# A change to a kernel

A Trainium2 kernel in raw Bass. Each change is traced through the code before it is run; then its result is given, and at the end why.

## The inputs

The reference program's inputs, by name, type and shape:

~~~text
x: float32 [625, 768]
src: int32 [20625]
dst: int32 [20625]
L0_gnn_W: float32 [768, 768]
L0_gnn_b: float32 [768]
L0_ffn_norm1_w: float32 [768]
L0_ffn_norm3_w: float32 [768]
L0_ffn_gate_w: float32 [8, 768]
L0_ffn_w1: float32 [8, 1024, 768]
L0_ffn_b1: float32 [8, 1024]
L0_ffn_w2: float32 [8, 768, 1024]
L0_ffn_b2: float32 [8, 768]
L0_ffn_w3: float32 [8, 1024, 768]
L0_ffn_b3: float32 [8, 1024]
L0_ffn_fc1_w: float32 [2048, 768]
L0_ffn_fc1_b: float32 [2048]
L0_ffn_fc2_w: float32 [768, 2048]
L0_ffn_fc2_b: float32 [768]
L1_gnn_W_fc: float32 [64, 64]
L1_gnn_attn_l: float32 [12, 64]
L1_gnn_attn_r: float32 [12, 64]
L1_gnn_W_res: float32 [64, 64]
L1_ffn_norm_w: float32 [768]
L1_ffn_router_w: float32 [8, 768]
L1_ffn_gate_w: float32 [8, 1536, 768]
L1_ffn_up_w: float32 [8, 1536, 768]
L1_ffn_down_w: float32 [8, 768, 1536]
~~~

## The kernel

This version passes the check below. Parts that the changes do not touch are left out, as marked.

~~~python
import concourse.bass as bass
from concourse import mybir
from contextlib import ExitStack
import struct
F32 = mybir.dt.float32
F16 = mybir.dt.float16
BF16 = mybir.dt.bfloat16
I32 = mybir.dt.int32
ALU = mybir.AluOpType
ACT = mybir.ActivationFunctionType
AX = mybir.AxisListType
T, D, H = 625, 768, 12
HD = D // H
# ... lines 14 to 16 left out
P, NT = 125, 5
# ... lines 18 to 26 left out
NPMAX = NE + (2 * T - NE) // B
# ... lines 28 to 31 left out
WS = 64.0
NEG = -1e30
BANK = 512
# ... lines 35 to 39 left out
class Phase:
    def __init__(self, sem, name, ic, gated, bias, n, rows):
# ... lines 42 to 44 left out
        self.cols = self.wide + (2 if bias else 0)
# ... lines 46 to 58 left out
        self.yv = sem(f"{name}_sums_out1")
        self.yt = sem(f"{name}_out_transposed")
        self.yr = sem(f"{name}_out_rows")
        self.stored = sem(f"{name}_out_stored")
        self.yfree = sem(f"{name}_out_free")
def bass_gnn_moe_stack(nc, x, src, dst, gnn_w, vecs, gate0, gate1, units0, units_s, units1,
                       bias_out, w_heads, attn_lr, out):
    ctx = ExitStack()
    with ctx:
        def sb(name, shape, dt=F32):
            return ctx.enter_context(nc.sbuf_tensor(name, shape, dt))
        def sem(name):
            return ctx.enter_context(nc.semaphore(name))
# ... lines 72 to 77 stand in the diff
        xf = sb("xf", [P, NT, D])
        big = sb("big", [128, 7500])
        ext = sb("ext", [128, 6500])
        logs = sb("logs", [P, NT, T])
        mask = sb("mask", [P, NT, T], BF16)
        raw01 = sb("raw01", [128, 2, 3 * D + 2])
        wh = sb("wh", [128, RING, 3 * D], F16)
        wl = sb("wl", [128, RING, 3 * D], F16)
        ident = sb("ident", [128, 128])
        ones = sb("ones", [128, 128])
        tri = sb("tri", [P, P])
        vec = sb("vec", [P, 2, D])
        gates = sb("gates", [128, 2, KC, NE])
# ... lines 91 to 111 left out
        cmbT = sb("cmbT", [NE + 1, T])
        cols = sb("cols", [P, 12, NT])
        a12 = sb("a12", [P, 2, NT, H])
        branch = sb("branch", [P, 2, NT, H])
        region = lambda t, a, n: t[:, a:a + n]
        tD = region(big, 0, KC * T).rearrange("p (c n) -> p c n", c=KC)
        CT = big[0:P, 3750:3750 + NT * T].rearrange("p (t n) -> p t n", t=NT)
        absent = wl[0:P, :, :].rearrange("p a n -> p (a n)").bitcast(F32)[:, 0:NT * T]\
            .rearrange("p (t n) -> p t n", t=NT)
        xrows = region(big, 0, 2 * D).rearrange("p (t d) -> p t d", t=2)
        yrows = region(big, 1536, 2 * D).rearrange("p (t d) -> p t d", t=2)
        xTh = region(big, 3072, 768).bitcast(F16).rearrange("p (c n) -> p c n", c=KC)
        xTl = region(big, 3840, 768).bitcast(F16).rearrange("p (c n) -> p c n", c=KC)
        sbuf = region(big, 4608, 512).rearrange("p (s n) -> p s n", s=2)
        tbuf = region(big, 5120, 512).rearrange("p (s n) -> p s n", s=2)
        hh = region(big, 5632, 256).bitcast(F16).rearrange("p (s n) -> p s n", s=2)
        hl = region(big, 5888, 256).bitcast(F16).rearrange("p (s n) -> p s n", s=2)
        bsm = region(big, 6144, 8).rearrange("p (s n) -> p s n", s=RING)
        wg = region(ext, 0, KC * D).rearrange("p (c n) -> p c n", c=KC)
        vst = [(wh if t < 3 else wl)[0:P, :, :].rearrange("p a n -> p (a n)")
               [:, (t % 3) * H * 256:(t % 3 + 1) * H * 256].rearrange("p (h c e) -> p h c e", h=H, c=4)
               for t in range(NT)]
        sides = region(big, 3840, 1875).bitcast(F16).rearrange("p (s q n) -> p s q n", s=3, q=2)
        outT = region(big, 5715, T)
        outn = big[0:P, 6340:6340 + NT * HD].rearrange("p (t e) -> p t e", t=NT)
        pT = ext[0:P, 0:6250].bitcast(F16).rearrange("p (s q k n) -> p s q k n", s=2, q=2, k=NT)
        ident16 = sb("ident16", [128, 128], F16)
        both = sb("both", [128, HD])
        raw32 = raw01[0:P, :, :].rearrange("p a n -> p (a n)")
        wl32 = wl[:, :, :].rearrange("p a n -> p (a n)").bitcast(F32)
        wh32 = wh[:, :, :].rearrange("p a n -> p (a n)").bitcast(F32)
        hot = wl32[:, 0:EU * (TP + TH) // 2].bitcast(F16).rearrange("p (s n) -> p s n", s=EU)
        hot2 = wl32[:, 0:EU * (TP + TH) // 2].rearrange("p (s n) -> p s n", s=EU)
        low_v = wl32[0:P, 2400:2400 + NT * TH].rearrange("p (t n) -> p t n", t=NT)
# ... lines 146 to 152 stand in the diff
        wpairT = wl32[:, 3548:3676]
        attn = raw32[0:2 * H, 7 * T:7 * T + 128]
        attnT = wl32[:, 3676:3700]
        pick = ext[0:H, 2000:2000 + H * P].rearrange("p (h n) -> p h n", h=H)
# ... lines 157 to 164 stand in the diff
        iota16 = sb("iota16", [P, TP], F16)
        ps = ctx.enter_context(nc.psum_tensor("ps", [128, 8 * BANK], F32))
        def bank(b, n=1):
            return ps[:, b * BANK:(b + n) * BANK]
        def tiles5(two_banks, parts):
# ... lines 170 to 178 stand in the diff
            return v.unsqueeze(2).to_broadcast([P, H, 2, HD])
        def count_banks(g):
            at = (g + 1) % 2 * 4
            b = bank(at, 4)[0:P, :].rearrange("p (t n) -> p t n", t=4)
            return b[:, :, 0:TH], b[:, 0:2, TH:TH + TQ]
        def score_bank(m, n0=0, n1=T):
            at = (0, 1, 0, 0, 1)[m % 5] * 1024
            return ps[0:P, at + n0:at + n1]
        def side_bank(s, t=None):
            v = bank(2, 2).bitcast(F16)[:, s * NT * 128:(s + 1) * NT * 128].rearrange("p (t n) -> p t n", t=NT)
            return v[:, :, 0:P] if t is None else v[:, t, 0:P]
        def yT(ph):
            return region(big, 6152, KC * ph.n).rearrange("p (c n) -> p c n", c=KC)
        def y_bank(b, n, ph):
            return bank(b, n).rearrange("p (c n) -> p c n", c=2 * n)[:, :, 0:ph.n]
# ... lines 194 to 248 left out
        s_gat = [sem(f"s_gat{t}") for t in range(NT)]
        s_ys = sem("s_ys")
        s_joined = sem("s_joined")
        s_add = sem("s_add")
        s_wl = sem("s_wl")
        s_fold = sem("s_fold")
        s_ft = sem("s_ft")
        s_ftv = sem("s_ftv")
        s_fta = sem("s_fta")
        s_a12 = sem("s_a12")
        s_arow = sem("s_arow")
        s_gm = sem("s_gm")
        s_gseq = sem("s_gseq")
# ... lines 262 to 268 stand in the diff
        s_ge = sem("s_ge")
        s_gpv = sem("s_gpv")
        s_gz = sem("s_gz")
        s_grec = sem("s_grec")
        s_gout = sem("s_gout")
        s_gadd = sem("s_gadd")
        s_done = sem("s_done")
        s_tpa = sem("s_tpa")
        s_cm = sem("s_cm")
        ph_s = Phase(sem, "shared", IS // 128, False, True, GS, x_shared)
        ph_0 = Phase(sem, "layer0", I0 // 128, True, True, B, x_slots)
        ph_1 = Phase(sem, "layer1", I1 // 128, True, False, B, x_slots)
        units = {id(ph_s): units_s, id(ph_0): units0, id(ph_1): units1}
        outs = {id(ph_s): y_shared, id(ph_0): y_slots, id(ph_1): y_slots}
        block = ctx.enter_context(nc.Block())
# ... lines 284 to 292 left out
        def ffn_sync(sp, ph, n_pass, routed):
            def expert(i):
                if not routed:
                    return 0
                return sp.value_load(tabi[0:1, 0:1, bass.ds(i, 1)].rearrange("p a n -> p (a n)"),
                                     min_val=0, max_val=NE - 1)
            def load(i, e, u):
                g = i * ph.ic + u
                sp.wait_ge(ph.hi, g + 1)
                sp.wait_ge(ph.lo, g + 1)
                w = units[id(ph)]
                unit = w[bass.ds(e, 1), u, :, :].rearrange("a p n -> p (a n)") if routed else w[u, :, :]
                sp.dma_start(raw[u % RING][:, 0:ph.cols], unit).then_inc(ph.raw[u % RING], 16)
            with sp.Fori(0, n_pass) as i:
# ... lines 307 to 334 left out
        def ffn_scalar(act, ph, n_pass):
            half = ph.n // 2
            def high(i, u):
# ... lines 338 to 340 left out
                if ph.bias:
                    nc.scalar.activation(bsm[:, u % RING, 0:1], raw[u % RING][:, ph.wide:ph.wide + 1], ACT.Copy)
                nc.scalar.activation(wh[:, u % RING, 0:ph.wide], raw[u % RING][:, 0:ph.wide], ACT.Copy,
                                     scale=WS).then_inc(ph.hi, 1)
            def x_high(i):
                for k in range(3):
                    act.wait_ge(ph.xt, i * 3 + k + 1)
                    src_ = bank(6 + k % 2).rearrange("p (c n) -> p c n", c=2)[:, :, 0:ph.n]
                    nc.scalar.activation(xTh[:, 2 * k:2 * k + 2, 0:ph.n], src_, ACT.Copy).then_inc(ph.xhi, 1)
            def rows_out(i, r):
                act.wait_ge(ph.yt, i * 3 + r + 1)
                act.wait_ge(ph.yfree, i + 1)
                nc.scalar.activation(yrows.rearrange("p t d -> p (t d)")[0:half, r * BANK:(r + 1) * BANK],
                                     bank(3)[0:half, :], ACT.Copy).then_inc(ph.yr, 1)
# ... lines 355 to 357 left out
            with act.Fori(0, n_pass) as i:
                for u in range(ph.ic):
# ... lines 360 to 367 left out
                    a = bank(4 + u % 2)[:, 0:ph.n]
                    nc.scalar.activation(sbuf[:, u % 2, 0:ph.n], a, ACT.Silu, bias=bias,
                                         scale=1.0 / WS).then_inc(ph.silu, 1)
# ... lines 371 to 375 left out
                nc.scalar.activation(yT(ph)[:, 0:4, :], y_bank(0, 2, ph), ACT.Copy,
                                     scale=1.0 / WS).then_inc(ph.ya, 1)
            for r in range(3):
                rows_out(n_pass, r)
        def ffn_vector(dve, ph, n_pass):
            def low(i, u):
# ... lines 382 to 386 left out
                nc.vector.scalar_tensor_tensor(
                    out=wl[:, u % RING, 0:ph.wide], in0=raw[u % RING][:, 0:ph.wide], scalar=WS,
                    in1=wh[:, u % RING, 0:ph.wide], op0=ALU.mult, op1=ALU.subtract).then_inc(ph.lo, 1)
            def x_low(i):
                for k in range(3):
                    dve.wait_ge(ph.xhi, i * 3 + k + 1)
                    src_ = bank(6 + k % 2).rearrange("p (c n) -> p c n", c=2)[:, :, 0:ph.n]
                    nc.vector.tensor_tensor(xTl[:, 2 * k:2 * k + 2, 0:ph.n], src_,
                                            xTh[:, 2 * k:2 * k + 2, 0:ph.n], ALU.subtract).then_inc(ph.xlo, 1)
# ... lines 396 to 399 left out
            with dve.Fori(0, n_pass) as i:
                for u in range(ph.ic):
# ... lines 402 to 406 left out
                    if ph.gated:
                        gate = bank(4 + u % 2)[:, 256:256 + ph.n]
# ... lines 409 to 418 left out
                        nc.vector.scalar_tensor_tensor(out=l_, in0=t_, scalar=1.0 / WS, in1=h_, op0=ALU.mult,
                                                       op1=ALU.subtract).then_inc(ph.h, 1)
                    else:
                        nc.vector.tensor_copy(h_, s_).then_inc(ph.hseq, 1)
                        dve.wait_ge(ph.hseq, g + 1)
                        nc.vector.tensor_tensor(l_, s_, h_, ALU.subtract).then_inc(ph.h, 1)
# ... lines 425 to 429 left out
        def ffn_tensor(pe, ph, n_pass):
# ... lines 431 to 437 left out
            def rows_transposed(k, wait):
                if wait is not None:
                    pe.wait_ge(ph.xlo, wait)
                for c in range(2):
                    for t in range(2):
                        ins = nc.tensor.transpose(
                            bank(6 + k % 2)[:, c * 256 + t * half:c * 256 + (t + 1) * half],
                            xrows[0:half, t, (2 * k + c) * 128:(2 * k + c + 1) * 128], ident[0:half, 0:half])
                ins.then_inc(ph.xt, 1)
            def up(i, u):
# ... lines 448 to 450 left out
                for m in range(2 if ph.gated else 1):
                    for c in range(KC):
                        w0 = m * D + c * 128
                        ins = three(bank(4 + u % 2)[:, m * 256:m * 256 + ph.n],
# ... lines 455 to 458 left out
            def down(i, u, first, last):
# ... lines 460 to 466 left out
                for c in range(KC):
                    o = ps[:, c * 256:c * 256 + ph.n]
                    w_ = slice(w0 + c * 128, w0 + (c + 1) * 128)
                    for k, (r_, l_) in enumerate(((hs, wh), (ls, wh), (hs, wl))):
                        ins = nc.tensor.matmul(o, l_[:, u % RING, w_], r_, start=first and k == 0 and c % 2 == 0,
                                               stop=last and k == 2, skip_group_check=True)
                ins.then_inc(ph.down, 1)
            def out_transposed(i, r):
# ... lines 475 to 478 left out
                for b in range(4):
                    t, c = divmod(4 * r + b, KC)
                    ins = nc.tensor.transpose(bank(3)[0:half, b * 128:(b + 1) * 128],
                                              yT(ph)[:, c, t * half:(t + 1) * half], ident[:, :])
# ... lines 483 to 508 left out
        def _(sp):
            for a, ends in enumerate((src, dst)):
                rows_e = ends.rearrange("(p c) -> p c", p=P)
                for p0, p1 in ((0, 112), (112, P)):
                    sp.dma_start(edges_i[p0:p1, a, :], rows_e[p0:p1, :]).then_inc(s_edge, 16)
            rows_x = x.rearrange("(t p) d -> p t d", p=P)
            for p0, p1 in ((0, 112), (112, P)):
                sp.dma_start(xres[p0:p1, :, :], rows_x[p0:p1, :, :]).then_inc(s_x, 16)
            sp.dma_start(wg[:, :, :], gnn_w.rearrange("(c p) n -> p c n", p=128)).then_inc(s_wg, 16)
            for v in range(2):
                sp.dma_start(vec[:, v, :], vecs[v, :].partition_broadcast(P)).then_inc(s_vec[v], 16)
            sp.dma_start(gates[:, 0, :, :], gate0.rearrange("(c p) e -> p c e", p=128)).then_inc(s_small, 16)
            sp.dma_start(gates[:, 1, :, :], gate1.rearrange("(c p) e -> p c e", p=128)).then_inc(s_small, 16)
            sp.dma_start(bout[:, :], bias_out).then_inc(s_small, 16)
            sp.wait_ge(s_const, C_ZERO)
            sp.dma_start(x_slots.rearrange("(t p) d -> p t d", p=B // 2),
                         raw01[0:B // 2, 0:1, 0:D].to_broadcast([B // 2, 2 * NTAB + 2, D])).then_inc(s_zero, 16)
            sp.dma_start(x_shared.rearrange("(t p) d -> p t d", p=GS // 2),
                         raw01[0:GS // 2, 0:1, 0:D].to_broadcast([GS // 2, 2 * NG + 2, D])).then_inc(s_zero, 16)
            sp.dma_start(y_slots[(NE + 1) * B:(NPMAX + 1) * B, :].rearrange("(t p) d -> p t d", p=B // 2),
                         raw01[0:B // 2, 0:1, 0:D].to_broadcast([B // 2, 2 * (NPMAX - NE), D])).then_inc(s_zero, 16)
            sp.wait_ge(s_zero, 48)
            sp.wait_ge(s_fence, ENGINES * F_GRAPH)
            sp.dma_start(vec[:, 0, :], vecs[2, :].partition_broadcast(P)).then_inc(s_vec[0], 16)
            sp.wait_ge(s_fence, ENGINES * F_MHA)
            sp.dma_start(vec[:, 1, :], vecs[3, :].partition_broadcast(P)).then_inc(s_vec[1], 16)
            sp.wait_ge(s_rowsok, R_XF0)
            sp.dma_start(x_shared[0:T, :].rearrange("(t p) d -> p t d", p=P), xf[:, :, :]).then_inc(s_lx, 16)
            ffn_sync(sp, ph_s, NG, False)
            sp.wait_ge(s_fence, ENGINES * F_SHARED)
            sp.dma_start(xf[:, :, :], y_shared[GS:GS + T, :].rearrange("(t p) d -> p t d", p=P)).then_inc(s_ys, 16)
            ffn_sync(sp, ph_0, passes(sp), True)
            sp.wait_ge(s_fold, 1)
            for q in range(2):
                for m in range(2):
                    sp.dma_start(wpair[64 * q:64 * q + 64, m, 64 * q:64 * q + 64],
# ... lines 545 to 550 stand in the diff
                sp.wait_ge(s_add, NT + t + 1)
                sp.dma_start(out[t * P:(t + 1) * P, :], xres[:, t, :]).then_inc(s_done, 16)
            sp.wait_ge(s_done, 16 * NT)
        @block.gpsimd
        def _(pool):
            for ph in (ph_s, ph_0, ph_1):
                pool.sem_inc(ph.hi, RING)
                pool.sem_inc(ph.lo, RING)
                pool.sem_inc(ph.down, RING)
                pool.sem_inc(ph.h, 2)
                pool.sem_inc(ph.ya, 1)
                pool.sem_inc(ph.yr, 1)
                pool.sem_inc(ph.yfree, 1)
# ... lines 564 to 571 left out
            nc.gpsimd.memset(ident[:, :], 0.0).then_inc(s_const, 1)
            nc.gpsimd.memset(ones[:, :], 1.0).then_inc(s_const, 1)
            pool.wait_ge(s_const, 5)
            nc.gpsimd.affine_select(out=ident[:, :], in_=ident[:, :], compare_op=ALU.not_equal, fill=1.0, base=0,
# ... lines 576 to 615 left out
            with pool.Fori(0, H) as h:
                pool.wait_ge(s_mfin, h + 2)
                at = z[:, :, bass.ds(h * HD, HD)]
# ... lines 619 to 629 left out
            def head_added(h):
                pool.wait_ge(s_gout, h + 1)
                at = z[:, :, h * HD:(h + 1) * HD]
                nc.gpsimd.tensor_tensor(at, at, headn[:, h % 2, :, :], ALU.add).then_inc(s_gadd, 1)
            for h in range(H):
                for t in range(NT):
                    pool.wait_ge(s_pow, h * NT + t + 1)
# ... lines 637 to 648 left out
        def _(act):
# ... lines 650 to 654 left out
            def squares():
                count["sq"] += 1
                act.wait_ge(s_var, count["sq"])
                for t in range(NT):
                    ins = nc.scalar.activation(xf[:, t, :], z[:, t, :], ACT.Square, accum_out=rs[:, 0, t:t + 1])
                ins.then_inc(s_sq, 1)
            def transposed_out():
                for c in range(1, KC, 2):
                    act.wait_ge(s_tp, KC * (count["tpa"] // 3) + c + 1)
                    nc.scalar.activation(tD[:, c, :].rearrange("p (t n) -> p t n", t=NT),
                                         tiles5(bank(6, 2), 128), ACT.Copy).then_inc(s_tpa, 1)
                    count["tpa"] += 1
            def upper_counts(g):
# ... lines 668 to 671 left out
                nc.scalar.activation(high_r[:, 0:4, :], main, ACT.Copy, bias=ROUND).then_inc(s_high, 1)
                nc.scalar.activation(high_r[:, 4, :].rearrange("p (a n) -> p a n", a=2), tail, ACT.Copy,
                                     bias=ROUND).then_inc(s_high, 1)
                act.wait_ge(s_high, 3 * g + 2)
                nc.scalar.activation(high_v[:, :, :], high_r[:, :, :], ACT.Copy, scale=1.0 / FIELD,
# ... lines 677 to 685 left out
            for t in range(NT):
                act.wait_ge(s_hmm, t + 1)
                nc.scalar.activation(xf[:, t, :], ps[0:P, (t % 2) * 1024:(t % 2) * 1024 + D], ACT.Copy)\
# ... lines 689 to 695 left out
            for t in range(NT):
                nc.scalar.activation(vst[t][:, :, 0:2, :], heads_twice(t), ACT.Copy).then_inc(s_vh, 1)
            act.wait_ge(s_zero, 48)
            def sides_out(h, q):
                act.wait_ge(s_sides, h + 1)
                for s, scale in ((0, 0.5), (1, 0.25)):
                    ins = nc.scalar.activation(sides[:, s, q, :].rearrange("p (t n) -> p t n", t=NT),
                                               side_bank(s), ACT.Copy, scale=scale)
                ins.then_inc(s_sidea, 1)
            def exp(j, m):
                act.wait_ge(s_mx, j * 10 + m + 1)
                nc.scalar.activation(prob32[:, m % 2, :], score_bank(m), ACT.Exp,
                                     bias=cols[:, m // 5, m % 5:m % 5 + 1],
                                     accum_out=cols[:, 2 + m // 5, m % 5:m % 5 + 1]).then_inc(s_exp, 1)
            def high(j, m):
# ... lines 711 to 713 left out
                nc.scalar.activation(pT[:, 0, q, :, t * P:(t + 1) * P], tiles5(bank(4, 2), P), ACT.Copy)\
                    .then_inc(s_mTh, 1)
            def sum_out(j, m):
                act.wait_ge(s_mpv, j * 10 + 5 * (m // 5) + 10)
                nc.scalar.activation(outT, bank(6, 2)[:, 0:T], ACT.Copy).then_inc(s_mout, 1)
# ... lines 719 to 750 left out
            nc.scalar.activation(pick, ident[0:H, 0:H].unsqueeze(2).to_broadcast([H, H, P]), ACT.Copy)
            act.wait_ge(s_wl, 16 * 6)
            nc.scalar.activation(wcols[:, :, 0:128], wpair[:, 0:1, :].to_broadcast([128, KC, 128]), ACT.Copy)
            act.wait_ge(s_fold, 2)
            nc.scalar.activation(wpairT, bank(6)[:, 0:128], ACT.Copy)
            nc.scalar.activation(attnT, bank(6)[:, 128:128 + 2 * H], ACT.Copy).then_inc(s_fold, 1)
            act.wait_ge(s_fold, 4)
            folded = bank(7)[:, 0:2 * H].rearrange("p (a c q) -> p q c a", a=2, q=2)
            to = wcols[:, :, 128:132].rearrange("p c (a q) -> p q c a", q=2)
            for q in range(2):
                ins = nc.scalar.activation(to[64 * q:64 * q + 64, q], folded[64 * q:64 * q + 64, q], ACT.Copy)
            ins.then_inc(s_fold, 1)
            fence(act, F_LAYER0)
            root()
            transposed_out()
            for t in range(NT):
                act.wait_ge(s_ft, t + 1)
                at = (4 * (t % 2) + 2) * BANK
                nc.scalar.activation(z[:, t, :], ps[0:P, at:at + D], ACT.Copy).then_inc(s_fta, 1)
            def edge_exp(h, t):
                n = h * NT + t
                act.wait_ge(s_masked, n + 1)
                if n >= NT:
                    act.wait_ge(s_gpv, n - NT + 1)
                nc.scalar.activation(prob[:, t, :], power[:, n % 4, :], ACT.Exp,
# ... lines 776 to 809 stand in the diff
            root()
            route()
            fence(act, F_GAT)
            fence(act, F_ROUTE1)
            ffn_scalar(act, ph_1, passes(act))
            fence(act, F_EXP1)
        @block.vector
        def _(dve):
            count = {"v": 0, "sq": 0, "tp": 0, "route": 0}
            def step(ins):
                count["v"] += 1
                ins.then_inc(s_v, 1)
                dve.wait_ge(s_v, count["v"])
            def root_of(dst_):
                count["sq"] += 1
                dve.wait_ge(s_sq, count["sq"])
                step(nc.vector.reciprocal(dst_, rs[:, 1, :]))
# ... lines 827 to 830 left out
            def layernorm():
# ... lines 832 to 840 left out
                for t in range(NT):
                    ins = nc.vector.tensor_scalar(z[:, t, :], xres[:, t, :], mv[:, t, 0:1], rs[:, 3, t:t + 1],
                                                  ALU.subtract, ALU.mult)
# ... lines 844 to 856 left out
            def transposed_out():
                for c in range(0, KC, 2):
                    dve.wait_ge(s_tp, KC * (count["tp"] // 3) + c + 1)
                    nc.vector.tensor_copy(tD[:, c, :].rearrange("p (t n) -> p t n", t=NT),
                                          tiles5(bank(4, 2), 128)).then_inc(s_tpe, 1)
# ... lines 862 to 871 left out
            def row_normed(t):
                return nc.vector.tensor_scalar(z[:, t, :], xres[:, t, :], mv[:, t, 0:1], rs[:, 3, t:t + 1],
                                               ALU.subtract, ALU.mult)
# ... lines 875 to 898 left out
            def upper_added(g):
                to, of = CT[:, :, TH - 1:T], high_v[:, :, 0:T - TH + 1]
# ... lines 901 to 945 left out
            nc.vector.tensor_copy(ident16[:, :], ident[:, :])
            for a in range(2):
                nc.vector.tensor_copy(both[64 * a:64 * a + 64, :], ident[64 * a:64 * a + 64, 64 * a:64 * a + 64])
# ... lines 949 to 951 left out
            for i in range(NT):
                dve.wait_ge(s_cT, i + 1)
                counts = tiles5(bank(4 + 2 * (i % 2), 2), P)
# ... lines 955 to 968 left out
            for i in range(NT):
                dve.wait_ge(s_agg, i + 1)
                step(nc.vector.tensor_tensor(z[:, i, :], ps[0:P, (i % 2) * 1024:(i % 2) * 1024 + D], xf[:, i, :],
# ... lines 972 to 978 left out
            for t in range(NT):
                dve.wait_ge(s_vh, t + 1)
                nc.vector.tensor_tensor(vst[t][:, :, 2:4, :], heads_twice(t), vst[t][:, :, 0:2, :],
                                        ALU.subtract).then_inc(s_vl, 1)
# ... lines 983 to 986 left out
            def top(j, m):
                dve.wait_ge(s_s, j * 10 + m + 1)
                nc.vector.tensor_reduce(cols[:, m // 5, m % 5:m % 5 + 1], score_bank(m), AX.X, ALU.max,
                                        negate=True).then_inc(s_mx, 1)
            def low(j, m):
                q, t = divmod(m, 5)
                dve.wait_ge(s_mTh, j * 10 + m + 1)
                nc.vector.tensor_tensor(pT[:, 1, q, :, t * P:(t + 1) * P], tiles5(bank(4, 2), P),
                                        pT[:, 0, q, :, t * P:(t + 1) * P], ALU.subtract).then_inc(s_mTl, 1)
            def sums_inverted(h, q):
                dve.wait_ge(s_exp, h * 5 + 7)
                nc.vector.reciprocal(cols[:, 4 + q, :], cols[:, 2 + q, :]).then_inc(s_mrec, 1)
            def fin(h, q):
# ... lines 1000 to 1002 left out
                nc.vector.tensor_tensor(outn, bank(6)[0:P, 0:NT * HD].rearrange("p (t e) -> p t e", t=NT),
                                        cols[:, 4 + q, :].unsqueeze(2).to_broadcast([P, NT, HD]), ALU.mult)\
# ... lines 1005 to 1026 left out
            def route(layer):
# ... lines 1028 to 1034 left out
                lg = bank(0)[0:P, 0:NT * NE].rearrange("p (t e) -> p t e", t=NT)
                step(nc.vector.tensor_reduce(top, lg, AX.X, ALU.max))
                nc.vector.tensor_tensor(tmp, lg, bc(top), ALU.subtract).then_inc(s_lge, 1)
                dve.wait_ge(s_sel, layer + 1)
                step(nc.vector.tensor_reduce(top, p, AX.X, ALU.add))
                step(nc.vector.reciprocal(top, top))
# ... lines 1041 to 1060 left out
                rank = bank(0)[0:P, 64:64 + NT * NE].rearrange("p (t e) -> p t e", t=NT)
                step(nc.vector.tensor_copy(s8[:, 0, :], bank(0)[0:P, 128:128 + NE]))
                step(nc.vector.tensor_scalar(s8[:, 1, :], s8[:, 0, :], float(B), None, ALU.is_gt))
                for k in range(2, (T - 1) // B + 1):
# ... lines 1065 to 1071 left out
                step(nc.vector.tensor_tensor(s8[:, 5, :], s8[:, at, :], s8[:, 1, :], ALU.subtract))
# ... lines 1073 to 1092 left out
            def combine(layer):
                if layer == 0:
# ... lines 1095 to 1098 left out
                    nc.vector.tensor_copy(cmbT[:, :].rearrange("e (t n) -> e t n", t=NT),
                                          tiles5(bank(0, 2), NE + 1)).then_inc(s_cmTv, 1)
                    for t in range(NT):
                        dve.wait_ge(s_bo, t + 1)
                        ins = nc.vector.tensor_tensor(xres[:, t, :], xres[:, t, :],
                                                      ps[0:P, (1 + t % 2) * 1024:(1 + t % 2) * 1024 + D], ALU.add)
# ... lines 1105 to 1129 left out
            nc.vector.memset(values[:, :, :, HD:HD + 1], 1.0)
            for t in range(NT):
                dve.wait_ge(s_ft, t + 1)
                for b in range(2):
                    at = (4 * (t % 2) + b) * BANK
                    three = ps[0:P, at:at + 3 * 132].rearrange("p (c n) -> p c n", c=3)
                    nc.vector.tensor_copy(
                        values[:, t, 6 * b:6 * b + 6, 0:HD].rearrange("p (c q) e -> p c q e", c=3),
# ... lines 1138 to 1142 left out
                ins.then_inc(s_ftv, 1)
            dve.wait_ge(s_ftv, NT)
            for k, share in enumerate((0.8, 0.2)):
                nc.vector.tensor_scalar(branch[:, k, :, :], a12[:, 0, :, :], share, None, ALU.mult)\
                    .then_inc(s_a12, 1)
            dve.wait_ge(s_a12, 2)
            dve.wait_ge(s_a12, 3)
            nc.vector.tensor_copy(a1T.rearrange("h (t n) -> h t n", t=NT), tiles5(bank(4, 2), H)).then_inc(s_a12, 1)
            def edge_top(h, t):
                if t == 0:
                    dve.wait_ge(s_arow, h + 1)
                n = h * NT + t
                if n >= 2:
# ... lines 1156 to 1206 stand in the diff
                ins = nc.vector.scalar_tensor_tensor(out=xres[:, t, :], in0=z[:, t, :], scalar=0.0,
                                                     in1=xres[:, t, :], op0=ALU.max, op1=ALU.add)
            step(ins)
            layernorm()
            rmsnorm(1e-6, 1, 32)
            dve.wait_ge(s_rowsok, R_XF1)
            route(1)
            fence(dve, F_GAT)
            fence(dve, F_ROUTE1)
            ffn_vector(dve, ph_1, passes(dve))
            fence(dve, F_EXP1)
            combine(1)
        @block.tensor
        def _(pe):
            count = {"tp": 0}
            def transpose_rows(rows_):
                for c in range(KC):
# ... lines 1224 to 1227 left out
                    o = bank(4 + 2 * (c % 2), 2)
                    for t in range(NT):
                        ins = nc.tensor.transpose(o[:, t * 128:t * 128 + P], rows_[:, t, c * 128:(c + 1) * 128],
                                                  ident[0:P, 0:P])
# ... lines 1232 to 1236 left out
            def edge_chunk(c, g, first, last):
                s, at = c % EU, (g + 1) % 2 * 4 * BANK
                pe.wait_ge(s_hot, c + 1)
                k = P + 1
                for i in range(4):
                    nc.tensor.matmul(ps[:, at + i * BANK:at + i * BANK + TH], hot[0:k, s, i * P:i * P + 128],
                                     hot[0:k, s, TP:TP + TH], start=first, stop=last, skip_group_check=True)
                for i in range(2):
                    ins = nc.tensor.matmul(ps[:, at + i * BANK + TH:at + i * BANK + TH + TQ],
                                           hot[0:k, s, 4 * P:4 * P + 128],
                                           hot[0:k, s, TP + i * TQ:TP + (i + 1) * TQ], start=False, stop=last,
                                           skip_group_check=True)
# ... lines 1249 to 1261 left out
            for t in range(NT):
                if t >= 2:
                    pe.wait_ge(s_hev, t - 1)
                for n0, n1 in ((0, BANK), (BANK, D)):
                    for c in range(KC):
                        ins = nc.tensor.matmul(ps[0:P, (t % 2) * 1024 + n0:(t % 2) * 1024 + n1],
                                               tD[:, c, t * P:(t + 1) * P], wg[:, c, n0:n1],
# ... lines 1269 to 1271 left out
            for i in range(NT):
                if i >= 2:
                    pe.wait_ge(s_cdv, i - 1)
                o = bank(4 + 2 * (i % 2), 2)
                for k in range(NT):
                    ins = nc.tensor.transpose(o[0:P, k * 128:k * 128 + P], CT[:, k, i * P:(i + 1) * P],
                                              ident[0:P, 0:P])
                ins.then_inc(s_cT, 1)
            pe.wait_ge(s_rowsok, R_HS)
            for i in range(NT):
                if i >= 2:
                    pe.wait_ge(s_aggv, i - 1)
                for n0, n1 in ((0, BANK), (BANK, D)):
                    for k in range(NT):
                        ins = nc.tensor.matmul(ps[0:P, (i % 2) * 1024 + n0:(i % 2) * 1024 + n1],
                                               CT[:, k, i * P:(i + 1) * P], xf[:, k, n0:n1],
# ... lines 1288 to 1300 left out
            def scores(j, m, last):
# ... lines 1302 to 1308 left out
                for n0, n1 in ((0, BANK), (BANK, T)):
                    for s in (1, 2):
                        ins = nc.tensor.matmul(score_bank(m, n0, n1), sides[:, 0, q, t * P:(t + 1) * P],
                                               sides[:, s, q, n0:n1], start=s == 1, stop=s == 2)
                ins.then_inc(s_s, 1)
            def mha_transposed(j, m):
# ... lines 1315 to 1317 left out
                for k in range(NT):
                    ins = nc.tensor.transpose(bank(4, 2)[0:P, k * 128:k * 128 + P],
                                              prob32[:, m % 2, k * P:(k + 1) * P], ident[0:P, 0:P])
                ins.then_inc(s_mT, 1)
            def weighted_chunk(h, q, k):
# ... lines 1323 to 1326 left out
                for s in range(2):
                    for n0, n1 in ((0, BANK), (BANK, T)):
                        ins = nc.tensor.matmul(bank(6, 2)[:, n0:n1], v, pT[:, s, q, k, n0:n1],
                                               start=k == 0 and s == 0, stop=k == NT - 1 and s == 1)
                ins.then_inc(s_mpv, 1)
            def sum_back(h):
                pe.wait_ge(s_mout, h + 1)
                for t in range(NT):
                    ins = nc.tensor.matmul(bank(6)[0:P, t * HD:(t + 1) * HD], outT[:, t * P:(t + 1) * P],
# ... lines 1336 to 1361 left out
            def route(layer, n_transposed, ok):
# ... lines 1363 to 1366 left out
                for t in range(NT):
                    for c in range(KC):
                        ins = nc.tensor.matmul(bank(0)[0:P, t * NE:(t + 1) * NE], tD[:, c, t * P:(t + 1) * P],
# ... lines 1370 to 1372 left out
                for t in range(NT + 1):
                    o = bank(0)[0:P, 64 + t * NE:64 + (t + 1) * NE] if t < NT else bank(0)[0:P, 128:128 + NE]
# ... lines 1375 to 1387 left out
            for t in range(NT):
                ins = nc.tensor.transpose(bank(0, 2)[0:NE + 1, t * 128:t * 128 + P], cmb[:, t, :], ident[0:P, 0:P])
            ins.then_inc(s_cmT, 1)
            pe.wait_ge(s_cmTv, 1)
            for t in range(NT):
                if t >= 2:
                    pe.wait_ge(s_bov, t - 1)
                for n0, n1 in ((0, BANK), (BANK, D)):
                    ins = nc.tensor.matmul(ps[0:P, (1 + t % 2) * 1024 + n0:(1 + t % 2) * 1024 + n1],
                                           cmbT[:, t * P:(t + 1) * P], bout[:, n0:n1], start=True, stop=True)
                ins.then_inc(s_bo, 1)
            pe.wait_ge(s_wl, 16 * 6)
            nc.tensor.transpose(bank(6)[:, 0:128], wpair[:, 0, :], ident[:, :])
            nc.tensor.transpose(bank(6)[:, 128:128 + 2 * H], attn, ident[0:2 * H, 0:2 * H]).then_inc(s_fold, 1)
            pe.wait_ge(s_fold, 3)
            nc.tensor.matmul(bank(7)[:, 0:2 * H], wpairT, attnT, start=True, stop=True).then_inc(s_fold, 1)
# ... lines 1404 to 1408 left out
            for t in range(NT):
                at = 4 * (t % 2) * BANK
# ... lines 1411 to 1413 left out
                for c in range(KC):
                    to = at + c // 3 * BANK + c % 3 * 132
                    nc.tensor.matmul(ps[0:P, to:to + 132], tD[:, c, t * P:(t + 1) * P], wcols[:, c, :],
                                     start=True, stop=True)
                    to = at + 2 * BANK + c * 128
                    ins = nc.tensor.matmul(ps[0:P, to:to + 128], tD[:, c, t * P:(t + 1) * P], wpair[:, 1, :],
                                           start=True, stop=True)
                ins.then_inc(s_ft, 1)
            pe.wait_ge(s_fta, NT)
            pe.wait_ge(s_a12, 2)
            for t in range(NT):
                ins = nc.tensor.transpose(bank(4, 2)[0:H, t * 128:t * 128 + P], a12[:, 0, t, :], ident[0:P, 0:P])
            ins.then_inc(s_a12, 1)
            def source_row(h):
                if h:
                    pe.wait_ge(s_gm, h * NT)
                for n0, n1 in ((0, BANK), (BANK, T)):
                    ins = nc.tensor.matmul(a_row[:, n0:n1], pick[:, h, :], a1T[:, n0:n1],
                                           start=True, stop=True)
                ins.then_inc(s_arow, 1)
            def shifts_transposed(h):
# ... lines 1435 to 1485 stand in the diff
            ffn_tensor(pe, ph_1, passes(pe))
            fence(pe, F_EXP1)
def kernel(x, src, dst, L0_gnn_W, L0_gnn_b, L0_ffn_norm1_w, L0_ffn_norm3_w, L0_ffn_gate_w, L0_ffn_w1, L0_ffn_b1,
           L0_ffn_w2, L0_ffn_b2, L0_ffn_w3, L0_ffn_b3, L0_ffn_fc1_w, L0_ffn_fc1_b, L0_ffn_fc2_w, L0_ffn_fc2_b,
           L1_gnn_W_fc, L1_gnn_attn_l, L1_gnn_attn_r, L1_gnn_W_res, L1_ffn_norm_w, L1_ffn_router_w,
           L1_ffn_gate_w, L1_ffn_up_w, L1_ffn_down_w):
    import numpy as np
    import concourse.bacc as bacc
    from concourse.bass_utils import run_bass_kernel_spmd
    def up_cols(w):
        w = np.asarray(w)
        lead = w.shape[:-2]
        w = w.reshape(*lead, w.shape[-2] // 128, 128, KC, 128)
# ... lines 1499 to 1509 left out
    arrays = {
        "x": np.asarray(x), "src": np.asarray(src), "dst": np.asarray(dst), "gnn_w": np.asarray(L0_gnn_W),
        "vecs": np.stack([np.asarray(v) for v in (L0_gnn_b, L0_ffn_norm1_w, L0_ffn_norm3_w, L1_ffn_norm_w)]),
        "gate0": np.asarray(L0_ffn_gate_w).T, "gate1": np.asarray(L1_ffn_router_w).T,
# ... lines 1514 to 1518 left out
        "w_heads": np.stack([np.asarray(L1_gnn_W_fc).T, np.asarray(L1_gnn_W_res).T], 1),
# ... lines 1520 to 1523 left out
    args = [nc.dram_tensor(k, v.shape, mybir.dt.from_np(v.dtype), kind="ExternalInput").ap()
            for k, v in arrays.items()]
    result = nc.dram_tensor("out_0", (T, D), F32, kind="ExternalOutput").ap()
# ... lines 1527 to 1529 left out
~~~

## The check

Each version is built for the chip and then run in the instruction-level simulator with its race detector on. The run must end, and the outputs must be finite and agree with the reference within bounds. A version can fail by a data race, a semaphore race, a deadlock, NaN or inf, wrong values, a read of memory that it has not written, or a refusal by the build. The simulator fills memory that was never written with NaN and refuses most reads of bytes that still belong to an earlier tile.

## Change 1, to the kernel above

~~~diff
--- before.py
+++ after.py
@@ -72,6 +72,7 @@
         x_slots = nc.dram_tensor("x_slots", [(NTAB + 1) * B, D], F32, kind="Internal").ap()
         y_slots = nc.dram_tensor("y_slots", [(NPMAX + 1) * B, D], F32, kind="Internal").ap()
         x_shared = nc.dram_tensor("x_shared", [(NG + 1) * GS, D], F32, kind="Internal").ap()
+        steep_d = nc.dram_tensor("steep_d", [3, T], F32, kind="Internal").ap()
         y_shared = nc.dram_tensor("y_shared", [(NG + 1) * GS, D], F32, kind="Internal").ap()
         xres = sb("xres", [P, NT, D])
         z = sb("z", [P, NT, D])
@@ -146,7 +147,7 @@
         high_r = wh32[0:P, 0:NT * TH].rearrange("p (t n) -> p t n", t=NT)
         high_v = wh32[0:P, 1600:1600 + NT * TH].rearrange("p (t n) -> p t n", t=NT)
         prob = raw32[:, 0:NT * T].rearrange("p (s n) -> p s n", s=NT)
-        steep = raw32[:, NT * T:(NT + 2) * T].rearrange("p (s n) -> p s n", s=2)
+        steep = ext[:, 0:3 * T].rearrange("p (s n) -> p s n", s=3)
         power = wl32[0:P, 0:4 * T].rearrange("p (s n) -> p s n", s=4)
         wcols = wl32[:, 2500:2500 + KC * 132].rearrange("p (c n) -> p c n", c=KC)
         wpair = wl32[:, 3292:3548].rearrange("p (m n) -> p m n", m=2)
@@ -157,8 +158,9 @@
         values = wh32[0:P, 0:NT * H * (HD + 1)].rearrange("p (t h e) -> p t h e", t=NT, h=H)
         a1T = big[0:H, 3750:4375]
         masked = big[0:P, 4375:4375 + 2 * T].rearrange("p (s n) -> p s n", s=2)
-        shiftT = big[0:2 * NT, 5625:5625 + 2 * P].rearrange("p (s n) -> p s n", s=2)
-        headn = big[0:P, 5875:5875 + 2 * NT * HD].rearrange("p (s t e) -> p s t e", s=2, t=NT)
+        shiftT = big[0:2 * NT, 5625:5625 + 3 * P].rearrange("p (s n) -> p s n", s=3)
+        headT = big[0:HD + 1, 6000:6000 + T]
+        headn = big[0:P, 6625:6625 + 2 * NT * HD].rearrange("p (s t e) -> p s t e", s=2, t=NT)
         rows = [[(big if t < 4 else ext)[0:P, (t % 4 * 2 + k) * D:(t % 4 * 2 + k + 1) * D] for k in range(2)]
                 for t in range(NT)]
         raw = [raw01[:, 0, :], raw01[:, 1, :], region(ext, 0, 3 * D + 2), region(ext, 2400, 3 * D + 2)]
@@ -170,9 +172,9 @@
             return two_banks[0:parts, 0:NT * 128].rearrange("p (t n) -> p t n", t=NT)[:, :, 0:P]
         a_row = ps[0:P, 0:T]
         flat_row = ps[0:P, 3 * BANK - 2 * P:3 * BANK - 2 * P + T]
-        steep_row = ps[0:P, 5 * BANK - 2 * P:5 * BANK - 2 * P + T]
-        shift_ps = bank(6)[0:2 * NT, 0:P]
-        sums = ps[0:P, 7 * BANK:7 * BANK + NT * (HD + 1)].rearrange("p (t e) -> p t e", t=NT)
+        sumsT = bank(4, 2)[0:HD + 1, 0:T]
+        sums = bank(6)[0:P, 0:NT * (HD + 1)].rearrange("p (t e) -> p t e", t=NT)
+        shift_ps = bank(7)[0:2 * NT, 0:P]
         prob32 = prob
         def heads_twice(t):
             v = xf[:, t, :].rearrange("p (h e) -> p h e", h=H)
@@ -262,7 +264,9 @@
         s_shift = sem("s_shift")
         s_shT = sem("s_shT")
         s_shTa = sem("s_shTa")
-        s_srow = sem("s_srow")
+        s_stw = sem("s_stw")
+        s_sumT = sem("s_sumT")
+        s_back = sem("s_back")
         s_frow = sem("s_frow")
         s_steep = sem("s_steep")
         s_pow = sem("s_pow")
@@ -545,6 +549,14 @@
                                  w_heads[:, m, :]).then_inc(s_wl, 16)
                 sp.dma_start(attn[:, 64 * q:64 * q + 64],
                              attn_lr.rearrange("a (h e) -> (a h) e", e=HD)).then_inc(s_wl, 16)
+            for h in range(H):
+                sp.wait_ge(s_shTa, h + 1)
+                if h >= 3:
+                    sp.wait_ge(s_pow, (h - 2) * NT)
+                sp.dma_start(steep_d[h % 3, :].rearrange("(t n) -> t n", t=NT),
+                             shiftT[NT:2 * NT, h % 3, :]).then_inc(s_stw, 16)
+                sp.wait_ge(s_stw, 16 * (h + 1))
+                sp.dma_start(steep[:, h % 3, :], steep_d[h % 3, :].partition_broadcast(128)).then_inc(s_steep, 16)
             sp.wait_ge(s_fence, ENGINES * F_ROUTE1)
             ffn_sync(sp, ph_1, passes(sp), True)
             for t in range(NT):
@@ -776,34 +788,36 @@
                                      bias=branch[:, 1, t, h:h + 1]).then_inc(s_ge, 1)
             def shift_out(h):
                 act.wait_ge(s_shT, h + 1)
-                if h >= 2:
-                    act.wait_ge(s_frow, h - 1)
-                nc.scalar.activation(shiftT[:, h % 2, :], shift_ps, ACT.Copy).then_inc(s_shTa, 1)
-            def steep_out(h):
-                act.wait_ge(s_srow, h + 1)
-                if h >= 2:
-                    act.wait_ge(s_pow, (h - 1) * NT)
-                nc.scalar.activation(steep[:, h % 2, :], steep_row, ACT.Copy).then_inc(s_steep, 1)
+                if h >= 3:
+                    act.wait_ge(s_frow, h - 2)
+                    act.wait_ge(s_stw, 16 * (h - 2))
+                nc.scalar.activation(shiftT[:, h % 3, :], shift_ps, ACT.Copy).then_inc(s_shTa, 1)
+            def sums_out(h):
+                act.wait_ge(s_gpv, h * NT + NT)
+                if h:
+                    act.wait_ge(s_back, h)
+                nc.scalar.activation(headT, sumsT, ACT.Copy).then_inc(s_sumT, 1)
             def head_out(h):
                 act.wait_ge(s_grec, h + 1)
                 if h >= 2:
                     act.wait_ge(s_gadd, h - 1)
                 for t in range(NT):
                     ins = nc.scalar.activation(headn[:, h % 2, t, :], sums[:, t, 0:HD], ACT.Copy,
-                                               scale=cols[:, 10 + h % 2, t:t + 1])
+                                               scale=cols[:, 9 + h % 2, t:t + 1])
                 ins.then_inc(s_gout, 1)
             shift_out(0)
-            steep_out(0)
+            shift_out(1)
             for h in range(H):
                 for t in range(NT):
                     edge_exp(h, t)
-                    if t == 0 and h + 1 < H:
-                        shift_out(h + 1)
-                    if t == 2:
-                        if h + 1 < H:
-                            steep_out(h + 1)
+                    if t == 0:
                         if h:
-                            head_out(h - 1)
+                            sums_out(h - 1)
+                        if h + 2 < H:
+                            shift_out(h + 2)
+                    if t == 2 and h:
+                        head_out(h - 1)
+            sums_out(H - 1)
             head_out(H - 1)
             root()
             squares()
@@ -1156,51 +1170,51 @@
                     dve.wait_ge(s_gm, n - 1)
                 nc.vector.tensor_tensor_reduce(out=masked[:, n % 2, :], in0=a_row, in1=mask[:, t, :],
                                                scale=1.0, scalar=-1e28, op0=ALU.add, op1=ALU.max,
-                                               accum_out=cols[:, h % 2, t:t + 1]).then_inc(s_gm, 1)
+                                               accum_out=cols[:, h % 3, t:t + 1]).then_inc(s_gm, 1)
             def shifts(h):
                 a2 = a12[:, 1, :, h]
-                both_ = cols[:, 4 + 2 * (h % 2):6 + 2 * (h % 2), :]
+                both_ = cols[:, 5 + 2 * (h % 2):7 + 2 * (h % 2), :]
                 dve.wait_ge(s_gm, h * NT + NT)
-                nc.vector.tensor_tensor(cols[:, 2, :], cols[:, h % 2, :], a2, ALU.add).then_inc(s_gseq, 1)
+                nc.vector.tensor_tensor(cols[:, 3, :], cols[:, h % 3, :], a2, ALU.add).then_inc(s_gseq, 1)
                 dve.wait_ge(s_gseq, h * 2 + 1)
-                nc.vector.scalar_tensor_tensor(out=cols[:, 3, :], in0=cols[:, 2, :], scalar=0.2, in1=cols[:, 2, :],
+                nc.vector.scalar_tensor_tensor(out=cols[:, 4, :], in0=cols[:, 3, :], scalar=0.2, in1=cols[:, 3, :],
                                                op0=ALU.mult, op1=ALU.max).then_inc(s_gseq, 1)
                 dve.wait_ge(s_gseq, h * 2 + 2)
                 if h >= 2:
                     dve.wait_ge(s_shT, h - 1)
-                nc.vector.tensor_tensor(both_[:, 0, :], a2, cols[:, 3, :], ALU.subtract)
-                nc.vector.scalar_tensor_tensor(out=both_[:, 1, :], in0=a2, scalar=0.2, in1=cols[:, 3, :],
+                nc.vector.tensor_tensor(both_[:, 0, :], a2, cols[:, 4, :], ALU.subtract)
+                nc.vector.scalar_tensor_tensor(out=both_[:, 1, :], in0=a2, scalar=0.2, in1=cols[:, 4, :],
                                                op0=ALU.mult, op1=ALU.subtract).then_inc(s_shift, 1)
             def edge_power(h, t):
                 n = h * NT + t
                 if t == 0:
                     dve.wait_ge(s_frow, h + 1)
-                    dve.wait_ge(s_steep, h + 1)
+                    dve.wait_ge(s_steep, 16 * (h + 1))
                 if n >= 4:
                     dve.wait_ge(s_ge, n - 3)
                 nc.vector.scalar_tensor_tensor(out=power[:, n % 4, :], in0=flat_row,
-                                               scalar=branch[:, 0, t, h:h + 1], in1=steep[:, h % 2, :],
+                                               scalar=branch[:, 0, t, h:h + 1], in1=steep[0:P, h % 3, :],
                                                op0=ALU.add, op1=ALU.max).then_inc(s_pow, 1)
             def sums_inverted(h):
-                dve.wait_ge(s_gpv, h * NT + NT)
+                dve.wait_ge(s_back, h + 1)
                 if h >= 2:
                     dve.wait_ge(s_gout, h - 1)
-                nc.vector.tensor_scalar(cols[:, 8, :], sums[:, :, HD], 1e-37, None, ALU.max).then_inc(s_gz, 1)
+                nc.vector.tensor_scalar(cols[:, 11, :], sums[:, :, HD], 1e-37, None, ALU.max).then_inc(s_gz, 1)
                 dve.wait_ge(s_gz, h + 1)
-                nc.vector.reciprocal(cols[:, 10 + h % 2, :], cols[:, 8, :]).then_inc(s_grec, 1)
-            for h in range(2):
+                nc.vector.reciprocal(cols[:, 9 + h % 2, :], cols[:, 11, :]).then_inc(s_grec, 1)
+            for h in range(3):
                 for t in range(NT):
                     edge_top(h, t)
                 shifts(h)
             for h in range(H):
                 for t in range(NT):
                     edge_power(h, t)
-                    if t == 1 and h:
+                    if t == 2 and h:
                         sums_inverted(h - 1)
-                if h + 2 < H:
+                if h + 3 < H:
                     for t in range(NT):
-                        edge_top(h + 2, t)
-                    shifts(h + 2)
+                        edge_top(h + 3, t)
+                    shifts(h + 3)
             sums_inverted(H - 1)
             dve.wait_ge(s_gadd, H)
             for t in range(NT):
@@ -1435,51 +1449,55 @@
                 pe.wait_ge(s_shift, h + 1)
                 if h:
                     pe.wait_ge(s_shTa, h)
-                nc.tensor.transpose(shift_ps, cols[:, 4 + 2 * (h % 2):6 + 2 * (h % 2), :]
+                nc.tensor.transpose(shift_ps, cols[:, 5 + 2 * (h % 2):7 + 2 * (h % 2), :]
                                     .rearrange("p a t -> p (a t)"), ident[0:P, 0:P]).then_inc(s_shT, 1)
-            def steep_rows(h):
+            def flat_rows(h):
                 pe.wait_ge(s_shTa, h + 1)
                 if h:
-                    pe.wait_ge(s_steep, h)
-                for t in range(NT):
-                    ins = nc.tensor.matmul(steep_row[:, t * P:(t + 1) * P], pick[0:2 * NT, NT + t, :],
-                                           shiftT[:, h % 2, :], start=True, stop=True)
-                ins.then_inc(s_srow, 1)
-            def flat_rows(h):
-                if h:
                     pe.wait_ge(s_pow, h * NT)
                 for t in range(NT):
                     ins = nc.tensor.matmul(flat_row[:, t * P:(t + 1) * P], pick[0:2 * NT, t, :],
-                                           shiftT[:, h % 2, :], start=True, stop=True)
+                                           shiftT[:, h % 3, :], start=True, stop=True)
                 ins.then_inc(s_frow, 1)
             def head_chunk(h, t):
                 if t == 0 and h:
+                    pe.wait_ge(s_sumT, h)
+                pe.wait_ge(s_ge, h * NT + t + 1)
+                for n0, n1 in ((0, BANK), (BANK, T)):
+                    ins = nc.tensor.matmul(sumsT[:, n0:n1], values[:, t, h, :], prob[:, t, n0:n1],
+                                           start=t == 0, stop=t == NT - 1)
+                ins.then_inc(s_gpv, 1)
+            def head_back(h):
+                pe.wait_ge(s_sumT, h + 1)
+                if h:
                     pe.wait_ge(s_gout, h)
-                pe.wait_ge(s_ge, h * NT + t + 1)
-                for i in range(NT):
-                    ins = nc.tensor.matmul(sums[:, i, :], prob[:, t, i * P:(i + 1) * P], values[:, t, h, :],
-                                           start=t == 0 and i == 0, stop=t == NT - 1, skip_group_check=True)
-                ins.then_inc(s_gpv, 1)
+                for t in range(NT):
+                    ins = nc.tensor.transpose(sums[:, t, :], headT[:, t * P:(t + 1) * P],
+                                              ident[0:HD + 1, 0:HD + 1])
+                ins.then_inc(s_back, 1)
             pe.wait_ge(s_a12, 4)
             source_row(0)
             shifts_transposed(0)
-            steep_rows(0)
+            source_row(1)
             flat_rows(0)
-            source_row(1)
+            shifts_transposed(1)
+            source_row(2)
             for h in range(H):
                 if h:
                     head_chunk(h - 1, 4)
+                if h + 3 < H:
+                    source_row(h + 3)
                 if h + 2 < H:
-                    source_row(h + 2)
-                if h + 1 < H:
-                    shifts_transposed(h + 1)
-                    steep_rows(h + 1)
+                    shifts_transposed(h + 2)
+                if h:
+                    head_back(h - 1)
                 head_chunk(h, 0)
                 if h + 1 < H:
                     flat_rows(h + 1)
                 for t in range(1, 4):
                     head_chunk(h, t)
             head_chunk(H - 1, 4)
+            head_back(H - 1)
             route(1, 4, R_XF1)
             fence(pe, F_GAT)
             fence(pe, F_ROUTE1)
~~~

### Trace

1. The diff, in order.
- New DRAM tensor `steep_d` [3, 625].
- `steep` moves from `raw32` to `ext[:, 0:1875]`, three slots.
- `shiftT` takes three slots at big 5625:6000. `headT` is new at 6000:6625. `headn` moves to 6625:7265.
- PSUM: `sumsT` in banks 4-5, `sums` in bank 6, `shift_ps` in bank 7. `steep_row` goes.
- Semaphores: `s_srow` goes; `s_stw`, `s_sumT` and `s_back` come; `s_steep` is now raised by DMAs.
- SP: two DMAs per head, shiftT to DRAM and then a broadcast into `steep`.
- ScalarE: `shift_out` over three slots, `sums_out` replaces `steep_out`, `head_out` scales by cols 9/10, and the loop is reordered.
- VectorE: cols renumbered, three heads primed, `s_steep` waited at 16 per head.
- TensorE: `steep_rows` removed, `head_chunk` transposed, `head_back` added, order changed.

2. Space. big has 7500 columns and `headn`, the last of the moved regions, ends at 7265. `pick` occupies ext 2000:3500, so `steep` at 0:1875 misses it. `cols` rows are 0-2 maxima, 3 and 4 temporaries, 5-8 the two `both_` pairs, 9-10 reciprocals, and 11 the clamped sum: twelve rows, none shared.

Does `steep` hit an earlier user of ext, such as `rows` for t=4 or raw[2]? The first steep DMA waits `s_shTa` 1, and `shift_out(0)` stands after `fence(act, F_LAYER0)` on ScalarE. The next `ffn_sync` stands behind `s_fence` F_ROUTE1. The fence body is left out; by its name and position these users are apart.

3. Operands. `headT` has HD+1 = 65 partitions, and `sumsT` matches: the stationary operand `values[:, t, h, :]` has 65 columns, and the moving parts are 512 and 113 wide, one bank each. The transpose back takes [65,125] to [125,65]; five fill 325 columns of bank 6. The DMA source `shiftT[NT:2*NT]` is five partitions of SBUF, and the broadcast source is DRAM. All are legal.

4. PSUM hazards. `head_chunk(h,0)` waits `s_sumT` h, so ScalarE has read banks 4-5. `sums_out` waits `s_gpv` h*5+5. `head_back` waits `s_sumT` h+1 and `s_gout` h, so bank 6 is free of `head_out(h-1)`. `sums_inverted` waits `s_back`, and `head_out` waits `s_grec`, so VectorE and ScalarE do not meet in bank 6. `shift_ps` is alone in bank 7, with `s_shT` and `s_shTa` each way. The early transposes into banks 4-5 precede `pe.wait_ge(s_a12, 4)`. No conflict stands.

5. Is there a cycle? Trip h=0: TensorE has done `shifts_transposed(0)` and (1) and `flat_rows(0)`. It asks `source_row(3)`, which needs `s_gm` 15; VectorE primes three heads, giving 15. `shifts_transposed(2)` needs `s_shift` 3 and `s_shTa` 2, and ScalarE issues `shift_out(0)` and (1) first.

Trip h=5: `head_chunk(4,4)` needs `s_ge` 25, issued before head 5. `head_back(4)` needs `s_sumT` 5, which follows `edge_exp(5,0)`; that needs pow 26 through the pool, whose inputs are `flat_rows(5)` from trip 4 and steep 5 from `shift_out(5)` in ScalarE's trip 3. VectorE's `sums_inverted(4)` comes after `edge_power(5,2)`, and ScalarE's `head_out(4)` after `edge_exp(5,2)`, which needs only that power.

Last trip: `sums_out(11)`, `head_back(11)`, `sums_inverted(11)` and `head_out(11)` follow one another. No cycle.

6. Slot reuse. `shift_out(3)` waits `s_frow` 1 and `s_stw` 16, covering both readers of slot 0. The DMA of head 3 waits `s_pow` 5, so head 0's power reads are over, and with them, if `s_steep` is trustworthy, the broadcast that fed them. `edge_top(3)` overwrites cols 0 after `shifts(0)` has waited `s_gseq`. `both_` for h=2 waits `s_shT` 1. `headT` for h waits `s_back` h. These close on the printed waits, with the condition on `s_steep` still open.

7. `s_stw`: after each write SP runs `sp.wait_ge(s_stw, 16 * (h + 1))` before anything else, so only one write is ever in flight on it. The read of `steep_d` is therefore ordered after its write, and the count is unambiguous.

8. `s_steep`: can two broadcasts be in flight on it at once? SP's sequence is: broadcast 0 issued, adding 16 to `s_steep`; then `wait_ge(s_shTa, 2)`; write 1; `wait_ge(s_stw, 32)`; broadcast 1 issued, adding 16 to the same semaphore. No line on SP waits `s_steep`. `s_shTa` 2 comes from `shift_out(1)`, which stands before any `edge_exp` on ScalarE and needs only `s_shT` 2; TensorE's `shifts_transposed(1)` needs `s_shift` 2 and `s_shTa` 1. None of these depends on broadcast 0 having landed. `s_stw` 32 concerns the writes to DRAM only.

VectorE's first consumer is `dve.wait_ge(s_steep, 16 * (h + 1))`, 16 for h=0. The sixteen can be made of some increments of broadcast 0 and some of broadcast 1. The Trainium skill's DMA page describes this case: each engine posts its own +1, and with two DMAs in flight on one semaphore a wait can pass before the earlier one has fully landed; being on one issuing queue does not order completion.

9. Does a later wait repair it? For h=2, SP waits `s_shTa` 3; `shift_out(2)` follows `edge_exp(0,0)`, which proves only that the wait for 16 passed. For h=3, `s_pow` 5 proves head 0 done, while broadcasts 1 and 2 may both be open. For h=6, `s_pow` 20 covers heads 0-3, leaving 4 and 5. So the overlap recurs through the loop, and every wait below the final 192 is ambiguous. Elsewhere, the printed code keeps in-flight DMAs apart by per-slot semaphores (`ph.raw[u % RING]`, `s_vec[v]`, `s_gat[t]`) or waits the total (`s_zero` 48, `s_wl` 96).

10. Forecast. Layout, PSUM ownership and issue order hold. The single fault found is `s_steep`, raised by overlapping broadcasts while VectorE waits intermediate multiples. It sits in the dependency structure and does not need a particular timing to be present, so the detector should report a semaphore race at the first heads. An unordered read of `steep` is the secondary consequence.

Verdict before the run: it fails with a semaphore race (chance of passing: 13 in 100).

### Result

The version failed with a semaphore race.

~~~text
SemaphoreRace: DVE (I-4106) waits for semaphore $180 s_steep >= 16, which can be met by SP (I-318) (incremented it to 16) and also by SP (I-322) (incremented it to 32): on hardware the wait may pass after either.
~~~

## Trying a fix

Step 8 found this: I-318 and I-322 are the broadcasts of heads 0 and 1, and DVE I-4106 is head 0's wait for 16 on `s_steep`. SP must see the earlier broadcasts' full count before issuing another; that needs no new semaphore.

~~~diff
--- before.py
+++ after.py
@@ -557,4 +557,6 @@
                              shiftT[NT:2 * NT, h % 3, :]).then_inc(s_stw, 16)
                 sp.wait_ge(s_stw, 16 * (h + 1))
+                if h:
+                    sp.wait_ge(s_steep, 16 * h)
                 sp.dma_start(steep[:, h % 3, :], steep_d[h % 3, :].partition_broadcast(128)).then_inc(s_steep, 16)
             sp.wait_ge(s_fence, ENGINES * F_ROUTE1)
~~~

Broadcast h now starts after all 16 * h earlier increments, so its own are ordered after those any earlier wait on VectorE counted. SP waits only for its own issued DMAs, so no cycle arises, and no memory or semaphore is added. Slot reuse still closes through `s_pow`. The remaining risk is a fault behind this one: the numerical result, or a left-out line sharing `ext` or `big`. Chance of passing: 85 in 100.

The patched version passed the check.

The pass confirms that ordering the broadcasts on `s_steep` clears the report and that the added wait closes no cycle; the patched version was not run on a chip. The fault is cured with more order than needed: consecutive broadcasts no longer overlap. "SP must see the earlier broadcasts' full count before issuing another" is too strong: on the shared semaphore it would also serve to order the next broadcast after VectorE's wait for the earlier count, and one semaphore per slot of `steep` would serve too.

## Why change 1 failed

The deciding rule is in the Trainium skill's DMA page: the engines of one DMA finish independently, so two DMAs in flight on one semaphore can fill a count before the earlier has landed. A chip could be harmed: `edge_power` could read partly stale `steep` (not run).

In the kernel before the change `s_steep` rose by 1 from ScalarE's `steep_out` activations, and no DMA was involved.

The trace in hindsight. Step 8 decided it, and step 9 showed that later waits do not mend it. Recounted, one clause is false: step 5 says that `edge_exp(5,2)` needs only that power, but `act.wait_ge(s_gpv, n - NT + 1)` also asks `s_gpv` 23 there. `head_chunk(4,2)` in TensorE's trip 4 gives it, so the finding of no cycle stands.

The separation of `steep` from earlier users of `ext` in step 2 rested on the left-out fence body. The mention of `s_gat[t]` in step 9 rested on its declaration alone. The patched version keeps the layout, the PSUM ownership and the issue order on the compute engines, so the check raised no objection to steps 2 to 7. The trace's secondary consequence, an unordered read of `steep`, goes with the same repair.

To carry over. When a buffer's producer changes from a compute engine to DMAs sharing one semaphore, check whether the next DMA is ordered after the consumer's wait for the previous one, or after the previous one's full count, for example by a wait on the issuing engine; if it is ordered after neither, an intermediate multiple of 16 does not tell which transfer has landed.
